# A change to a kernel

A Trainium2 kernel in raw Bass. Each change is traced through the code before it is run; then its result is given, and at the end why.

## The inputs

The reference program's inputs, by name, type and shape:

~~~text
x: float32 [8, 256, 512]
ctx_2048: float32 [8, 256, 512]
L0_xattn_Wh: float32 [4, 128, 128]
L0_xattn_wg_w: float32 [512, 512]
L0_xattn_wo_w: float32 [512, 512]
L0_xattn_gn_gamma: float32 [512]
L0_xattn_gn_beta: float32 [512]
L0_ffn_w1: float32 [1408, 512]
L0_ffn_w2: float32 [512, 1408]
L0_ffn_w3: float32 [1408, 512]
L1_xattn_Wi: float32 [1536, 16]
L1_xattn_bi: float32 [16]
L1_xattn_Wf: float32 [1536, 16]
L1_xattn_bf: float32 [16]
L1_xattn_ln_scale: float32 [512]
L1_ffn_norm_w: float32 [512]
L1_ffn_gate_w: float32 [32, 512]
L1_ffn_w13: float32 [32, 512, 512]
L1_ffn_w2: float32 [32, 256, 512]
L1_ffn_shared_gate_w: float32 [512, 256]
L1_ffn_shared_up_w: float32 [512, 256]
L1_ffn_shared_down_w: float32 [256, 512]
~~~

## The kernel

This version passes the check below. Parts that the changes do not touch are left out, as marked.

~~~python
from contextlib import ExitStack, contextmanager
import numpy as np
import concourse.bass as bass
from concourse import mybir
ALU = mybir.AluOpType
ACT = mybir.ActivationFunctionType
AX = mybir.AxisListType
F32 = mybir.dt.float32
F32R = mybir.dt.float32r
BF16 = mybir.dt.bfloat16
I32 = mybir.dt.int32
U32 = mybir.dt.uint32
ds = bass.ds
P = 128
B, S, D = 8, 256, 512
KD = D // P
CB = S // P
T = B * S
NT = T // P
LN_EPS = 1e-5
# ... lines 21 to 23 left out
F0 = 1408
KF = F0 // P
Q_EPS = 1e-5
ROUND = float(1.5 * 2 ** 23)
NH = 16
# ... lines 29 to 33 left out
NE, TOPK, FI = 32, 4, 256
# ... lines 35 to 38 left out
class Steps:
    def __init__(self, eng, sem):
        self.eng, self.sem, self.n, self.base = eng, sem, 0, 0
    def did(self, ins):
        ins.then_inc(self.sem, 1)
        self.n += 1
    def settle(self):
        self.eng.wait_ge(self.sem, self.base + self.n)
    def then(self, ins):
        self.did(ins)
        self.settle()
    @contextmanager
    def loop(self, lo, hi, per):
        before = self.n
        with self.eng.Fori(lo, hi) as i:
            self.base, self.n = (i - lo) * per + before, 0
            yield i
            assert self.n == per, f"{self.sem}: {self.n} steps in a round"
        self.base, self.n = 0, before + (hi - lo) * per
def shape_constants():
# ... lines 59 to 64 left out
    first = dect[:P].reshape(P, H0 * S)
# ... lines 66 to 70 left out
    before = (r[:, None] < r[None, :]).astype(np.float32)
# ... lines 72 to 77 left out
def program(nc, a, out, upto=99):
    with ExitStack() as top:
        held = [ExitStack(), []]
        def sem(name):
            held[1].append(held[0].enter_context(nc.semaphore(name)))
            return held[1][-1]
        def clear_semaphores():
            with nc.Block() as block:
                @block.gpsimd
                def _(pool):
                    nums = sorted(s.num for s in held[1])
                    runs = [n for n in nums if n - 1 not in nums]
                    for lo in runs:
                        hi = next(n for n in range(lo, 257) if n not in nums)
                        pool.sem_clear(range(lo, hi))
# ... lines 93 to 96 left out
        def psum(st, name, shape, dt=F32):
            return st.enter_context(nc.psum_tensor(name, shape, dt))
        def sbuf(st, name, shape, dt=F32):
            return st.enter_context(nc.sbuf_tensor(name, shape, dt))
        x = sbuf(top, "x_res", [P, NT, D])
        ident = sbuf(top, "ident", [P, P])
        powers = sbuf(top, "powers", [P, 2])
# ... lines 104 to 106 left out
        with ExitStack() as st:
            tern = {n: sbuf(st, f"tern_{n}", [P, KF * D], BF16) for n in ("w1", "w3", "w2")}
            w_mean = sbuf(st, "w_mean", [P, 3])
            raw = sbuf(st, "raw", [P, KF * D])
            with ExitStack() as sr:
                retention(nc, sr, sem, sbuf, psum, a, x, x_rows, ctx_rows, ident, powers, tern, w_mean, raw, upto)
            if upto >= 2:
                bit_ffn(nc, st, sem, sbuf, psum, eo_d, x, ident, powers, tern, w_mean)
        clear_semaphores()
        if upto >= 3:
            with ExitStack() as st:
                mlstm(nc, st, sem, sbuf, psum, scratch_dram, a, x, ctx_rows, ident, powers, upto)
        if upto >= 4:
            with ExitStack() as st:
                experts(nc, st, sem, sbuf, psum, scratch_dram, eo_d, a, x, ident, powers, out)
# ... lines 122 to 129 left out
class Norm:
    def __init__(self, nc, st, sem, sbuf, name, lanes):
        self.nc = nc
        self.st6 = sbuf(st, f"{name}_st6", [P, lanes, 6])
        self.mv = sbuf(st, f"{name}_mv", [P, lanes, 2])
        self.ve = sbuf(st, f"{name}_ve", [P, lanes])
        self.rstd = sbuf(st, f"{name}_rstd", [P, lanes])
        self.var_ready = sem(f"{name}_var_ready")
        self.rstd_ready = sem(f"{name}_rstd_ready")
    def stats(self, steps, sources, eps):
        for c, src in enumerate(sources):
            steps.did(self.nc.vector.bn_stats(self.st6[:, c, :], src))
        steps.settle()
        self.nc.vector.tensor_copy(self.ve[:, 0:1], self.st6[:, 0, 0:1])
        for c in range(len(sources)):
            steps.did(self.nc.vector.bn_aggr(self.mv[:, c, :], self.st6[:, c, :]))
        steps.settle()
        self.nc.vector.tensor_scalar(self.ve[:, 0:len(sources)], self.mv[:, 0:len(sources), 1], eps, None,
                                     ALU.add).then_inc(self.var_ready, 1)
    def power(self, pool, powers, n, lanes):
        pool.wait_ge(self.var_ready, n)
        self.nc.gpsimd.tensor_tensor(self.rstd[:, 0:lanes], self.ve[:, 0:lanes],
                                     powers[:, 0:1].to_broadcast([P, lanes]), ALU.pow).then_inc(self.rstd_ready, 1)
def retention(nc, st, sem, sbuf, psum, a, x, x_rows, ctx_rows, ident, powers, tern, w_mean, raw, upto):
# ... lines 154 to 164 left out
    def load_raw(eng, j, dst):
        src = a[f"L0_ffn_{names[j]}"].rearrange("(j p) d -> p j d", p=P)
        eng.dma_start(dst[:].rearrange("p (j d) -> p j d", j=src.shape[1]), src).then_inc(raw_in[j], 16)
    def abs_sum(act, j, src):
        act.wait_ge(raw_in[j], 16)
        nc.scalar.activation(tern[names[j]][:], src[:], ACT.Abs, accum_out=rsum[:, j:j + 1]).then_inc(abs_done, 1)
    def mean(pool, steps, j):
# ... lines 172 to 175 left out
        nc.gpsimd.tensor_tensor(wrec[:, j:j + 1], m, powers[:, 1:2], ALU.pow).then_inc(mean_ready, 1)
    def ternary(steps, weights, start, n):
        cols = ds(start, n)
        for j, src in weights:
            steps.did(nc.vector.tensor_scalar(src[:, cols], src[:, cols], wrec[:, j:j + 1], ROUND, ALU.mult, ALU.add))
        steps.settle()
        for j, src in weights:
            steps.did(nc.vector.tensor_scalar(src[:, cols], src[:, cols], ROUND, 1.0, ALU.subtract, ALU.min))
        steps.settle()
        for j, src in weights:
            steps.did(nc.vector.tensor_scalar(tern[names[j]][:, cols], src[:, cols], -1.0, None, ALU.max))
    with ExitStack() as sa:
# ... lines 188 to 195 left out
        xn = sbuf(sa, "xn", [P, CB, D])
# ... lines 197 to 200 left out
        norm = Norm(nc, sa, sem, sbuf, "ln0", CB)
# ... lines 202 to 204 left out
        fill_done, dve_step = sem("fill_done"), sem("r_dve_step")
        setup_ps, setup_sb = sem("setup_ps"), sem("setup_sb")
        xn_ready, xt_ps, ct_ps, xt_sb, ct_sb = (sem(n) for n in ("xn_ready", "xt_ps", "ct_ps", "xt_sb", "ct_sb"))
# ... lines 208 to 229 left out
        def _(pool):
            steps = Steps(pool, pool_step)
            nc.gpsimd.memset(zeros[:], 0.0).then_inc(fill_done, 1)
            nc.gpsimd.memset(powers[:, 0:1], -0.5).then_inc(fill_done, 1)
            nc.gpsimd.memset(powers[:, 1:2], -1.0).then_inc(fill_done, 1)
# ... lines 235 to 243 left out
        def _(dve):
            steps = Steps(dve, dve_step)
            def normalise(b, i, u):
# ... lines 247 to 249 left out
                dve.wait_ge(norm.rstd_ready, b + 1)
                for c in range(CB):
                    nc.vector.tensor_scalar(xn[:, c, :], x[:, ds(CB * b + c, 1), :], norm.mv[:, c, 0:1],
                                            norm.rstd[:, c:c + 1], ALU.subtract, ALU.mult).then_inc(xn_ready, 1)
            def copies(b, src_sem, counts, ring_at, dst, done):
                for c in range(CB):
                    dve.wait_ge(src_sem, 2 * b + c + 1)
                    nc.vector.tensor_copy(dst(c), ring[ring_at[c]][:].rearrange("p (k n) -> p k n", n=P)).then_inc(done, 1)
# ... lines 258 to 305 left out
        def _(pe):
# ... lines 307 to 320 left out
            def turn(dst, src, done):
                for k in range(KD):
                    last = nc.tensor.transpose(dst[:, k * P:(k + 1) * P], src[:, k * P:(k + 1) * P], ident[:])
                last.then_inc(done, 1)
            def batch(b, i, u, first=False):
                for c in range(CB):
                    pe.wait_ge(xn_ready, 2 * b + c + 1)
                    if not first:
                        pe.wait_ge(*((q_sb, 2 * b), (v_sb, 2 * b))[c])
                    turn(ring[2 * c], xn[:, c, :], xt_ps)
                    if c == 0:
                        pe.wait_ge(c_in[u], 16 * i + 16)
                    if not first:
                        pe.wait_ge(*((v_sb, 2 * b - 1), (w_sb, 2 * b - 1))[c])
                    turn(ring[2 * c + 1], cx[:, u, c, :], ct_ps)
                for c in range(CB):
                    pe.wait_ge(xt_sb, 2 * b + c + 1)
                    if c == 0 and not first:
# ... lines 339 to 365 left out
            batch(0, 0, 0, first=True)
            batch(1, 0, 1)
            with pe.Fori(1, B // 2) as i:
                batch(2 * i, i, 0)
                batch(2 * i + 1, i, 1)
    with ExitStack() as sb_:
# ... lines 372 to 380 left out
        norm = Norm(nc, sb_, sem, sbuf, "gn", CB)
        wo_in, dve_step = sem("wo_in"), sem("gn_dve_step")
        o_ps, y_ready, y_ps, y_scaled, z_ready, p_ps, x_added = (
            sem(n) for n in ("o_ps", "y_ready", "y_ps", "y_scaled", "z_ready", "p_ps", "x_added"))
# ... lines 385 to 397 left out
        def _(pool):
            steps = Steps(pool, pool_step)
            steps.n = MEAN_STEPS
            with pool.Fori(0, QUIET + 1) as b:
                norm.power(pool, powers, b + 1, CB)
            mean(pool, steps, 1)
            mean(pool, steps, 2)
            with pool.Fori(QUIET + 1, B) as b:
                norm.power(pool, powers, b + 1, CB)
        def pv(b):
            for c in range(CB):
# ... lines 409 to 415 left out
                last.then_inc(o_ps, 1)
        @block.tensor
        def _(pe):
            def batch(b, first=False, final=False):
                for c in range(CB):
                    pe.wait_ge(y_ready, 2 * b + c + 1)
                    if not first:
# ... lines 423 to 428 left out
                for c in range(CB):
                    pe.wait_ge(z_ready, 2 * b + c + 1)
                    if not first:
                        pe.wait_ge(x_added, 2 * b + c - 1)
# ... lines 433 to 438 left out
            batch(0, first=True)
            with pe.Fori(1, B - 1) as b:
# ... lines 441 to 443 left out
        def _(act):
            def batch(b):
                for c in range(CB):
                    act.wait_ge(y_ps, 2 * b + c + 1)
                    for k in range(KD):
                        last = nc.scalar.activation(zt[:, c, k * P:(k + 1) * P], y_bank[c][:, k * P:(k + 1) * P],
                                                    ACT.Identity, bias=bet[:, k:k + 1], scale=gam[:, k:k + 1])
# ... lines 451 to 453 left out
            def rest(lo, hi):
                with act.Fori(lo, hi) as b:
# ... lines 456 to 462 left out
        def _(dve):
            steps = Steps(dve, dve_step)
            def normalise(b):
                dve.wait_ge(o_ps, 2 * b + CB)
                norm.stats(steps, [o_bank[c][:] for c in range(CB)], GN_EPS)
                dve.wait_ge(norm.rstd_ready, b + 1)
                for c in range(CB):
                    nc.vector.tensor_scalar(y[:, c, :], o_bank[c][:], norm.mv[:, c, 0:1], norm.rstd[:, c:c + 1],
                                            ALU.subtract, ALU.mult).then_inc(y_ready, 1)
            def gate(b):
                for c in range(CB):
                    dve.wait_ge(y_scaled, 2 * b + c + 1)
                    z = zt[:, c, :].rearrange("p (k n) -> p k n", n=P)
                    nc.vector.tensor_tensor(z, z, wt[:, :, ds(S * b + c * P, P)], ALU.mult).then_inc(z_ready, 1)
            def residual(b):
                for c in range(CB):
                    dve.wait_ge(p_ps, 2 * b + c + 1)
                    nc.vector.tensor_tensor(x[:, ds(CB * b + c, 1), :], x[:, ds(CB * b + c, 1), :], p_bank[c][:],
                                            ALU.add).then_inc(x_added, 1)
            def batch(b):
                gate(b)
                normalise(b + 1)
                residual(b)
            normalise(0)
            with steps.loop(0, QUIET, 4) as b:
                batch(b)
            dve.wait_ge(mean_ready, 3)
            part = KF * D // (B - 1 - QUIET)
            with steps.loop(QUIET, B - 1, 10) as b:
                batch(b)
                ternary(steps, [(1, raw), (2, raw2)], (b - QUIET) * part, part)
            gate(B - 1)
            residual(B - 1)
def bit_ffn(nc, st, sem, sbuf, psum, eo_d, x, ident, powers, tern, w_mean):
    w1t = sbuf(st, "w1t", [P, KD, F0], BF16)
    w3t = sbuf(st, "w3t", [P, KD, F0], BF16)
    w2t = sbuf(st, "w2t", [P, KF, D], BF16)
    identb = sbuf(st, "identb", [P, P], BF16)
    xn = sbuf(st, "f_xn", [P, D])
    big = sbuf(st, "f_big", [P, 1])
    deq = sbuf(st, "f_deq", [P, 2])
    scl = sbuf(st, "f_scl", [P, 1])
    d13 = sbuf(st, "f_d13", [P, 2, 2])
    xq = sbuf(st, "f_xq", [P, D], BF16)
    xqt = sbuf(st, "f_xqt", [P, KD, P], BF16)
    sil = sbuf(st, "f_silu", [P, F0])
    hid = sbuf(st, "f_hid", [P, F0])
    hq = sbuf(st, "f_hq", [P, F0], BF16)
    hqt = sbuf(st, "f_hqt", [P, KF, P], BF16)
    hbig = sbuf(st, "f_hbig", [P, 1])
    hscl = sbuf(st, "f_hscl", [P, 1])
    hdeq = sbuf(st, "f_hdeq", [P, 2])
    hd2 = sbuf(st, "f_hd2", [P, 2])
    g_bank = psum(st, "g_bank", [P, 3, 512])
    u_bank = psum(st, "u_bank", [P, 3, 512])
    ta = psum(st, "turn_a", [P, 512])
# ... lines 519 to 532 stand in the diff
            for j0 in range(0, KF, KA):
                n = min(KA, KF - j0)
                jobs.append(([tern[src][:, (j0 + j) * D + k * P:(j0 + j) * D + (k + 1) * P] for j in range(n)],
                             dst[:, k, j0 * P:(j0 + n) * P].rearrange("p (j n) -> p j n", n=P)))
    for f0 in range(0, KF, 2):
        n = min(2, KF - f0)
        jobs.append(([tern["w2"][:, m * F0 + (f0 + j) * P:m * F0 + (f0 + j + 1) * P] for j in range(n) for m in range(KD)],
                     w2t[:, f0:f0 + n, :].rearrange("p f (m n) -> p (f m) n", n=P)))
    zero_row = sbuf(st, "f_zero_row", [P, D])
    zero_ready, zeroed = sem("f_zero_ready"), sem("f_zeroed")
    FILLS = 8
    block = st.enter_context(nc.Block())
    @block.sync
    def _(sp):
        sp.wait_ge(zero_ready, 1)
        per = NE * CAP // FILLS
        for n in range(FILLS):
# ... lines 550 to 561 stand in the diff
        for n, (pieces, _) in enumerate(jobs):
            if n >= 2:
                pe.wait_ge(wt_sb[n % 2], n // 2)
            for j, piece in enumerate(pieces):
                last = nc.tensor.transpose((tab, tbb)[n % 2][:, j, :], piece, identb[:])
            last.then_inc(wt_ps, 1)
        for e in range(2):
            pe.wait_ge(wt_sb[e], (len(jobs) + 1 - e) // 2)
# ... lines 570 to 646 stand in the diff
        steps = Steps(dve, dve_step)
        nc.vector.tensor_copy(identb[:], ident[:]).then_inc(idb_ready, 1)
        for n, (pieces, dst) in enumerate(jobs):
# ... lines 650 to 702 stand in the diff
    W = DH + 1
    gate_d = scratch_dram("gate_d", [2, B, NH, S])
    negm_d = scratch_dram("negm_d", [BH, S])
    qt_d = scratch_dram("qt_d", [B, P, KD * S])
    kt_d = scratch_dram("kt_d", [B, P, KD * S])
    g_t = sbuf(st, "g_t", [P, CB, BH])
    floor_t = sbuf(st, "floor_t", [P, CB, BH])
    with ExitStack() as sa:
        wraw = sbuf(sa, "m_wraw", [P, 3 * KD, 2 * NH])
        bias = sbuf(sa, "m_bias", [2 * NH, 1])
        cx = sbuf(sa, "m_cx", [P, 2, CB, D])
        xn = sbuf(sa, "m_xn", [P, CB, D])
        qt = sbuf(sa, "m_qt", [P, 2, KD, S])
        kt = sbuf(sa, "m_kt", [P, 2, KD, S])
        gts = sbuf(sa, "m_gts", [2 * NH, 2, S])
        ring = [psum(sa, f"m_ring{i}", [P, 512]) for i in range(5)]
        norm = Norm(nc, sa, sem, sbuf, "ln2", CB)
        w_in, w_sum = sem("m_w_in"), sem("m_w_sum")
        c_in = [sem(f"m_c_in{u}") for u in range(2)]
        stored = [sem(f"m_stored{u}") for u in range(2)]
        dve_step, xn_ready, xt_ps, ct_ps, xt_sb, ct_sb, g_ps, g_sb = (
            sem("m_" + n) for n in ("dve_step", "xn_ready", "xt_ps", "ct_ps", "xt_sb", "ct_sb", "g_ps", "g_sb"))
        block = sa.enter_context(nc.Block())
        @block.sync
        def _(sp):
            for u in range(2):
                sp.dma_start(cx[:, u], ctx_rows[:, CB * u:CB * u + CB, :]).then_inc(c_in[u], 16)
            for k, n in enumerate(("Wi", "Wf")):
                sp.dma_start(wraw[:, :, k * NH:(k + 1) * NH],
                             a["L1_xattn_" + n].rearrange("(k p) n -> p k n", p=P)).then_inc(w_in, 16)
            for k, n in enumerate(("bi", "bf")):
                sp.dma_start(bias[k * NH:(k + 1) * NH, :],
                             a["L1_xattn_" + n].rearrange("(p o) -> p o", o=1)).then_inc(w_in, 16)
# ... lines 736 to 746 left out
            with sp.Fori(0, B // 2 - 1) as i:
# ... lines 748 to 756 left out
        def _(pool):
            with pool.Fori(0, B) as b:
                norm.power(pool, powers, b + 1, CB)
        @block.vector
        def _(dve):
            steps = Steps(dve, dve_step)
            dve.wait_ge(w_in, 64)
            nc.vector.tensor_tensor(wraw[:, KD:2 * KD, :], wraw[:, KD:2 * KD, :], wraw[:, 2 * KD:3 * KD, :],
                                    ALU.add).then_inc(w_sum, 1)
            def normalise(b):
                norm.stats(steps, [x[:, ds(CB * b + c, 1), :] for c in range(CB)], LN_EPS)
                dve.wait_ge(norm.rstd_ready, b + 1)
                if not isinstance(b, int) or b:
                    dve.wait_ge(xt_ps, 2 * b)
                for c in range(CB):
                    nc.vector.tensor_scalar(xn[:, c, :], x[:, ds(CB * b + c, 1), :], norm.mv[:, c, 0:1],
                                            norm.rstd[:, c:c + 1], ALU.subtract, ALU.mult).then_inc(xn_ready, 1)
            def copies(b, u, i):
                if not isinstance(i, int) or i:
# ... lines 776 to 784 left out
            with steps.loop(1, B // 2 - 1, 8) as i:
# ... lines 786 to 792 left out
        def _(act):
            def batch(b, u, i):
                if not isinstance(i, int) or i:
                    act.wait_ge(stored[u], 64 * i)
                for c in range(CB):
                    act.wait_ge(xt_ps, 2 * b + c + 1)
                    nc.scalar.copy(qt[:, u, :, c * P:(c + 1) * P],
                                   ring[2 * c][:].rearrange("p (k n) -> p k n", n=P)).then_inc(xt_sb, 1)
                act.wait_ge(g_ps, b + 1)
                nc.scalar.activation(gts[:, u, :], ring[4][0:2 * NH, 0:S], ACT.Identity, bias=bias[:]).then_inc(g_sb, 1)
# ... lines 803 to 805 left out
            with act.Fori(1, B // 2) as i:
# ... lines 807 to 809 left out
        def _(pe):
            def batch(b, u, i, first=False):
                for c in range(CB):
                    pe.wait_ge(xn_ready, 2 * b + c + 1)
                    if not first:
                        pe.wait_ge(xt_sb, 2 * b + c - 1)
                    for k in range(KD):
                        last = nc.tensor.transpose(ring[2 * c][:, k * P:(k + 1) * P], xn[:, c, k * P:(k + 1) * P], ident[:])
# ... lines 818 to 820 left out
                    if not first:
# ... lines 822 to 827 left out
                if not first:
# ... lines 829 to 833 left out
                last.then_inc(g_ps, 1)
            pe.wait_ge(w_sum, 1)
            batch(0, 0, 0, first=True)
            batch(1, 1, 0)
            with pe.Fori(1, B // 2) as i:
                for u in range(2):
                    batch(2 * i + u, u, i)
    with ExitStack() as sg:
# ... lines 842 to 844 left out
        i_in, soft_ready, fl_in, dve_step, act_step, g_ready, fl_ready, t_ps, t_sb, negm_ready, negm_out = (
            sem("d_" + n) for n in ("i_in", "soft_ready", "fl_in", "dve_step", "act_step", "g_ready", "fl_ready",
# ... lines 847 to 856 left out
        def _(act):
            steps = Steps(act, act_step)
            act.wait_ge(i_in, 32)
            steps.then(nc.scalar.activation(soft[:], fg[:], ACT.Abs))
            steps.then(nc.scalar.activation(soft[:], soft[:], ACT.Exp, scale=-1.0))
            nc.scalar.activation(soft[:], soft[:], ACT.Ln, bias=1.0).then_inc(soft_ready, 1)
            act.wait_ge(fl_in, 1)
            nc.scalar.activation(fl[:], fl[:], ACT.Exp, scale=-1.0).then_inc(fl_ready, 1)
        @block.vector
        def _(dve):
            steps = Steps(dve, dve_step)
            steps.did(nc.vector.memset(zero[:], 0.0))
            dve.wait_ge(soft_ready, 1)
            steps.then(nc.vector.scalar_tensor_tensor(soft[:], fg[:], 0.0, soft[:], ALU.min, ALU.subtract))
            steps.then(nc.vector.tensor_tensor_scan(cum[:], soft[:], zero[:], 0.0, ALU.add, ALU.add))
            nc.vector.tensor_tensor(g[:], ig[:], cum[:], ALU.subtract).then_inc(g_ready, 1)
            dve.wait_ge(g_ready, 1)
            steps.then(nc.vector.tensor_tensor_scan(m[:], g[:], g[:], -3e38, ALU.max, ALU.max))
            nc.vector.tensor_scalar(negm[:], m[:], -1.0, None, ALU.mult).then_inc(negm_ready, 1)
            nc.vector.tensor_tensor(fl[:], cum[:], m[:], ALU.add).then_inc(fl_in, 1)
# ... lines 877 to 880 left out
        def _(pe):
            for n, (src, ready) in enumerate(((g, g_ready), (fl, fl_ready))):
                pe.wait_ge(ready, 1)
                for c in range(CB):
                    last = nc.tensor.transpose(tg[:, (2 * n + c) * P:(2 * n + c + 1) * P], src[:, c * P:(c + 1) * P], ident[:])
                last.then_inc(t_ps, 1)
    with ExitStack() as sh:
# ... lines 888 to 908 left out
        (fills, dve_step, g_staged, v_staged, masked, d_ready, qk_ps, c_ready, pv_ps, h_sb, h_read, hc_in, hc_ready,
         sq_ready, var_ready, rs_ready, pool_step, x_added) = (
            sem("h_" + n) for n in ("fills", "dve_step", "g_staged", "v_staged", "masked", "d_ready", "qk_ps",
# ... lines 912 to 917 left out
        def after(eng, semaphore, value):
            if not isinstance(value, int) or value > 0:
                eng.wait_ge(semaphore, value)
# ... lines 921 to 948 left out
        def _(pool):
# ... lines 950 to 952 left out
            def centre(b, u):
                pool.wait_ge(hc_in, b + 1)
                nc.gpsimd.tensor_tensor(hb[:, u], hb[:, u], mu[:].unsqueeze(3).to_broadcast([P, CB, NH, DH]),
                                        ALU.subtract).then_inc(hc_ready, 1)
            def finish(b, u):
# ... lines 958 to 964 left out
                nc.gpsimd.tensor_tensor(rs[:].rearrange("p c h -> p (c h)"), var[:].rearrange("p c h -> p (c h)"),
                                        powers[:, 0:1].to_broadcast([P, CB * NH]), ALU.pow).then_inc(rs_ready, 1)
# ... lines 967 to 969 left out
                nc.gpsimd.tensor_tensor(x[:, ds(CB * b, CB), :], x[:, ds(CB * b, CB), :], flat, ALU.add).then_inc(x_added, 1)
# ... lines 971 to 977 left out
        def _(act):
            def stage_g(b, m, u):
                act.wait_ge(ld[u], LOADS * m + LOADS)
                after(act, c_ready, 2 * NG * (b - 1))
                nc.scalar.copy(gst[:, u], g_t[:, :, ds(b * NH, NH)]).then_inc(g_staged, 1)
            def stage_v(b, u):
                nc.scalar.copy(va[:, u, :, :, 0:DH], cx[:, u].rearrange("p c (h e) -> p c h e", e=DH)).then_inc(v_staged, 1)
            def decays(b, k, u):
# ... lines 986 to 994 left out
                last.then_inc(d_ready, 1)
            def take(b, k, u):
# ... lines 997 to 999 left out
                nc.scalar.copy(hr[:, u, :, HG * k:HG * (k + 1), :], pvb[k % 2][:]).then_inc(h_sb, 1)
# ... lines 1001 to 1062 left out
        def _(dve):
            steps = Steps(dve, dve_step)
            dve.wait_ge(cst_in, 32)
            def mask(m, k, u):
                heads = slice(HG * k, HG * (k + 1))
                dve.wait_ge(ld[u], LOADS * m + LOADS)
                nc.vector.tensor_tensor(nm[:, u, heads, 0::2, :], nm[:, u, heads, 0:2, :],
                                        future[:].unsqueeze(1).unsqueeze(1).to_broadcast([P, HG, 2, P]),
                                        ALU.add).then_inc(masked, 1)
            def weigh(b, k):
                n = NG * b + k
                dve.wait_ge(d_ready, n + 1)
                after(dve, pv_ps, n - 1)
                for f in range(2):
                    heads = slice(HH * f, HH * (f + 1))
                    dve.wait_ge(qk_ps, 2 * n + f + 1)
                    nc.vector.scalar_tensor_tensor(cm[:, k % 2, heads], qk[:, heads, 0:3 * P], float(DH) ** -0.5,
                                                   dm[:, k % 2, heads].rearrange("p j c n -> p j (c n)"),
                                                   ALU.mult, ALU.mult).then_inc(c_ready, 1)
            def divide(b, u):
# ... lines 1083 to 1087 left out
                dve.wait_ge(x_added, OPEN + b - 1)
                nc.vector.tensor_tensor(hb[:, u], hr[:, u, :, :, 0:DH], nrm[:].unsqueeze(3).to_broadcast([P, CB, NH, DH]),
                                        ALU.mult).then_inc(h_read, 1)
# ... lines 1091 to 1093 left out
                nc.vector.tensor_scalar(mu[:], mu[:], 1.0 / DH, None, ALU.mult).then_inc(hc_in, 1)
            def variance(b):
# ... lines 1096 to 1098 left out
                nc.vector.tensor_scalar(var[:], var[:], 1.0 / DH, M_EPS, ALU.mult, ALU.add).then_inc(var_ready, 1)
# ... lines 1100 to 1118 left out
def experts(nc, st, sem, sbuf, psum, scratch_dram, eo_d, a, x, ident, powers, out):
# ... lines 1120 to 1131 left out
    def load_w13(eng, e, u):
        eng.dma_start(w13[:, u], a["L1_ffn_w13"][ds(e, 1)].rearrange("e (k p) f -> p (e k) f", p=P)).then_inc(w13_in[u], 16)
    def load_w2(eng, e, u):
        eng.dma_start(w2[:, u], a["L1_ffn_w2"][ds(e, 1)].rearrange("e (k p) f -> p (e k) f", p=P)).then_inc(w2_in[u], 16)
    with ExitStack() as sa:
# ... lines 1137 to 1156 left out
        norm = Norm(nc, sa, sem, sbuf, "ln3", CB)
        (e_in, w_in, gwt_ps, gwt_sb, dve_step, xl_ready, base_ready, ms_ready, me_ready, rr_ready, r_ready, r_free,
         r_ps, rt_sb, l_ps, l_sb, g_ps, u_ps, sil_ready, av_ready, d_ps, added) = (
            sem("e_" + n) for n in ("in", "w_in", "gwt_ps", "gwt_sb", "dve_step", "xl_ready", "base_ready", "ms_ready",
# ... lines 1161 to 1185 left out
        def _(pool):
            pool.sem_inc(base_ready, OPEN)
            with pool.Fori(0, B) as b:
                norm.power(pool, powers, b + 1, CB)
                pool.wait_ge(me_ready, b + 1)
                nc.gpsimd.tensor_tensor(rr[:], me[:], powers[:, 0:1].to_broadcast([P, CB]), ALU.pow).then_inc(rr_ready, 1)
                pool.wait_ge(xl_ready, b + 1)
                xb = x[:, ds(CB * b, CB), :]
                nc.gpsimd.tensor_tensor(xb, xb, xl[:], ALU.add).then_inc(base_ready, 1)
        @block.vector
        def _(dve):
# ... lines 1197 to 1201 left out
            def prepare(b, u):
                norm.stats(steps, [x[:, ds(CB * b + c, 1), :] for c in range(CB)], LN_EPS)
                dve.wait_ge(norm.rstd_ready, b + 1)
                dve.wait_ge(base_ready, OPEN + b)
                for c in range(CB):
                    last = nc.vector.tensor_scalar(xl[:, c, :], x[:, ds(CB * b + c, 1), :], norm.mv[:, c, 0:1],
                                                   norm.rstd[:, c:c + 1], ALU.subtract, ALU.mult)
                last.then_inc(xl_ready, 1)
                dve.wait_ge(ms_ready, CB * b + CB)
                nc.vector.tensor_scalar(me[:], ms[:], 1.0 / D, M_EPS, ALU.mult, ALU.add).then_inc(me_ready, 1)
                dve.wait_ge(rr_ready, b + 1)
                dve.wait_ge(r_free, b + 1)
                dve.wait_ge(r_ps, OPEN + b - 1)
                for c in range(CB):
                    last = nc.vector.scalar_tensor_tensor(r[:, u, c, :], xl[:, c, :], rr[:, c:c + 1], nw[:], ALU.mult, ALU.mult)
                last.then_inc(r_ready, 1)
            def middle(b, u):
                dve.wait_ge(l_ps, b + 1)
                nc.vector.tensor_copy(logits[:, ds(CB * b, CB), :],
                                      lbank[:, 0:CB * NE].rearrange("p (c n) -> p c n", n=NE)).then_inc(l_sb, 1)
                dve.wait_ge(u_ps, OPEN + b + 1)
                dve.wait_ge(sil_ready, OPEN + b + 1)
                dve.wait_ge(d_ps, OPEN + b - 1)
                nc.vector.tensor_tensor(av[:, u], gsil[:], ubank[:], ALU.mult).then_inc(av_ready, 1)
            def residual(b):
                dve.wait_ge(d_ps, OPEN + b + 1)
                dve.wait_ge(base_ready, OPEN + b + 1)
                for c in range(CB):
                    xb = x[:, ds(CB * b + c, 1), :]
                    last = nc.vector.tensor_tensor(xb, xb, dbank[c][:], ALU.add)
                last.then_inc(added, 1)
# ... lines 1233 to 1247 left out
        def _(act):
            def squares(b):
                act.wait_ge(xl_ready, b + 1)
                for c in range(CB):
                    act.wait_ge(ms_ready, CB * b + c) if not (isinstance(b, int) and b == 0 and c == 0) else None
                    nc.scalar.activation(sq[:], xl[:, c, :], ACT.Square, accum_out=ms[:, c:c + 1]).then_inc(ms_ready, 1)
            def turned(b, u):
                act.wait_ge(r_ps, OPEN + b + 1)
                act.wait_ge(u_ps, OPEN + b - 1)
# ... lines 1257 to 1259 left out
            def silu(b):
                act.wait_ge(g_ps, b + 1)
                act.wait_ge(av_ready, OPEN + b)
                nc.scalar.activation(gsil[:], gbank[:], ACT.Silu).then_inc(sil_ready, 1)
            act.sem_inc(sil_ready, OPEN)
# ... lines 1265 to 1277 left out
        def _(pe):
# ... lines 1279 to 1292 left out
            def up(b, u):
                pe.wait_ge(rt_sb, b + 1)
                pe.wait_ge(l_sb, b + 1)
                for c in range(CB):
                    for k in range(KD):
                        last = nc.tensor.matmul(lbank[:, c * NE:(c + 1) * NE], rt[:, u, k, c * P:(c + 1) * P], gwt[:, k, :],
                                                start=k == 0, stop=k == KD - 1)
                last.then_inc(l_ps, 1)
                for bank, wgt, done, freed in ((gbank, sg, g_ps, sil_ready), (ubank, su, u_ps, av_ready)):
                    pe.wait_ge(freed, OPEN + b)
                    for f in range(KI):
                        for k in range(KD):
                            last = nc.tensor.matmul(bank[:, f, :], wgt[:, k, f * P:(f + 1) * P], rt[:, u, k, :],
                                                    start=k == 0, stop=k == KD - 1)
                    last.then_inc(done, 1)
            def down(b, u):
                pe.wait_ge(av_ready, OPEN + b + 1)
                pe.wait_ge(added, b + 1)
                for c in range(CB):
                    for f in range(KI):
                        last = nc.tensor.matmul(dbank[c][:], av[:, u, f, c * P:(c + 1) * P], sd[:, f, :],
                                                start=f == 0, stop=f == KI - 1)
                last.then_inc(d_ps, 1)
# ... lines 1316 to 1327 left out
    with ExitStack() as sr:
# ... lines 1329 to 1347 left out
        lo = sbuf(sr, "rt_lo", [P, NT * TOPK])
        hi = sbuf(sr, "rt_hi", [P, NT * TOPK])
# ... lines 1350 to 1357 left out
        tiles = sbuf(sr, "rt_tiles", [P, NE])
# ... lines 1359 to 1366 left out
        cst_in, dve_step, step2, ex_in, ex_ready, mask_ready, ranked, hot_ready, hot_used, tile_ps = (
            sem("rt_" + n) for n in ("cst_in", "dve_step", "step2", "ex_in", "ex_ready", "mask_ready", "ranked",
# ... lines 1369 to 1400 left out
        def _(dve):
# ... lines 1402 to 1409 left out
            nc.vector.tensor_tensor(ex[:], m8[:, :, 0:TOPK], m8[:, :, 0:1].to_broadcast([P, NT, TOPK]),
                                    ALU.subtract).then_inc(ex_in, 1)
# ... lines 1412 to 1419 left out
            nc.vector.tensor_tensor(maskb[:].rearrange("p (t n) -> p t n", n=NE), mask[:], oh[:, 3], ALU.add).then_inc(mask_ready, 1)
# ... lines 1421 to 1444 left out
            nc.vector.tensor_copy(utile_w[:], utile[:].to_broadcast([P, P])).then_inc(mask_ready, 1)
# ... lines 1446 to 1480 left out
    with ExitStack() as se:
# ... lines 1482 to 1544 left out
        def _(pe):
# ... lines 1546 to 1550 left out
            def up(i, s, e):
                at = ds(e % SPLIT, 1)
                hi, lo = xt[s]
                pe.wait_ge(w13_lo, e + 1)
                pe.wait_ge(xt_lo, 2 * i + s + 1)
                for k in range(KD):
                    nc.tensor.matmul(hbank[s][:], hi[:, k, :], w13p[0][:, at, k, :], start=k == 0, stop=False)
                    nc.tensor.matmul(hbank[s][:], hi[:, k, :], w13p[1][:, at, k, :], start=False, stop=False)
                    last = nc.tensor.matmul(hbank[s][:], lo[:, k, :], w13p[0][:, at, k, :], start=False, stop=k == KD - 1)
                last.then_inc(h_ps, 1)
# ... lines 1561 to 1565 left out
            def down(i, s, e, between=None):
                at = ds(e % SPLIT, 1)
                hi, lo = avt[s]
                pe.wait_ge(w2_lo, e + 1)
                pe.wait_ge(at_hi, 2 * i + s + 1)
                pe.wait_ge(eo_sb, OPEN + 2 * i + s - 1)
                for f in range(KI):
                    nc.tensor.matmul(obank[s][:], hi[:, f, :], w2p[0][:, at, f, :], start=f == 0, stop=False)
                    nc.tensor.matmul(obank[s][:], hi[:, f, :], w2p[1][:, at, f, :], start=False, stop=False)
                    if between and f == 0:
                        between()
                pe.wait_ge(at_lo, 2 * i + s + 1)
                for f in range(KI):
                    last = nc.tensor.matmul(obank[s][:], lo[:, f, :], w2p[0][:, at, f, :], start=False, stop=f == KI - 1)
                last.then_inc(eo_ps, 1)
# ... lines 1581 to 1597 left out
            first = experts_of(0)
# ... lines 1599 to 1604 left out
        def _(act):
            def turned(i, s):
                act.wait_ge(xt_ps, OPEN + 2 * i + s + 1)
                nc.scalar.copy(xt[s][0][:], xbank[s][:].rearrange("p (k n) -> p k n", n=P)).then_inc(xt_hi, 1)
            def silu(i, s):
                act.wait_ge(h_ps, 2 * i + s + 1)
                act.wait_ge(av_ready, OPEN + 2 * i + s - 1)
                nc.scalar.activation(gs[s][:], hbank[s][:, 0:FI], ACT.Silu).then_inc(gs_ready, 1)
            def turned_act(i, s):
                act.wait_ge(at_ps, OPEN + 2 * i + s + 1)
                act.wait_ge(eo_ps, OPEN + 2 * i + s - 1)
                nc.scalar.copy(avt[s][0][:], abank[s][:].rearrange("p (f n) -> p f n", n=P)).then_inc(at_hi, 1)
# ... lines 1617 to 1622 left out
            with act.Fori(0, n + 1) as i:
# ... lines 1624 to 1629 left out
                for s in range(2):
                    act.wait_ge(eo_ps, OPEN + 2 * i + s + 1)
                    act.wait_ge(eo_out[s], 16 * i + 16)
                    nc.scalar.copy(eo[s][:], obank[s][:]).then_inc(eo_sb, 1)
# ... lines 1634 to 1639 left out
        def _(dve):
# ... lines 1641 to 1659 left out
            def gated(i, s):
                dve.wait_ge(gs_ready, 2 * i + s + 1)
                dve.wait_ge(at_ps, OPEN + 2 * i + s - 1)
                nc.vector.tensor_tensor(av[s][:], gs[s][:], hbank[s][:, FI:2 * FI], ALU.mult).then_inc(av_ready, 1)
# ... lines 1664 to 1682 left out
    with ExitStack() as sc:
# ... lines 1684 to 1688 left out
        sx_ready, dve_step, y_ready, y_free = (sem("c_" + n) for n in ("sx_ready", "dve_step", "y_ready", "y_free"))
# ... lines 1690 to 1706 left out
        def _(dve):
            steps = Steps(dve, dve_step)
            dve.sem_inc(y_ready, 2)
            with steps.loop(0, NT // 2, 2 * (TOPK - 1)) as i:
                for u in range(2):
# ... lines 1712 to 1714 left out
                    for k in range(TOPK):
                        ins = nc.vector.scalar_tensor_tensor(
# ... lines 1717 to 1748 left out
~~~

## The check

Each version is built for the chip and then run in the instruction-level simulator with its race detector on. The run must end, and the outputs must be finite and agree with the reference within bounds. A version can fail by a data race, a semaphore race, a deadlock, NaN or inf, wrong values, a read of memory that it has not written, or a refusal by the build. The simulator fills memory that was never written with NaN and refuses most reads of bytes that still belong to an earlier tile.

## Change 1, to the kernel above

~~~diff
--- before.py
+++ after.py
@@ -519,14 +519,20 @@
     tb = psum(st, "turn_b", [P, 512])
     tab, tbb = (t[:].bitcast(BF16).rearrange("p (k n) -> p k n", n=P) for t in (ta, tb))
     KA = 8
+    nmr = sbuf(st, "f_nmr", [P, 1])
+    nmean = sbuf(st, "f_nmean", [P, 1])
+    minus = sbuf(st, "f_minus", [P, 1])
+    round_up = sbuf(st, "f_round", [P, 1])
     norm = Norm(nc, st, sem, sbuf, "ln1", 1)
-    dve_step, act_step = sem("f_dve_step"), sem("f_act_step")
+    dve_step = sem("f_dve_step")
     idb_ready = sem("f_identb")
     wt_ps = sem("f_wt_ps")
     wt_sb = [sem("f_wt_sb_even"), sem("f_wt_sb_odd")]
-    xq_ready, xqt_ps, xqt_sb, g_ps, u_ps, sil_ready, u_used, hq_ready, hta_ps, htb_ps, hta_sb, htb_sb, o_ps, x_added = (
-        sem("f_" + n) for n in ("xq_ready", "xqt_ps", "xqt_sb", "g_ps", "u_ps", "sil_ready", "u_used", "hq_ready",
-                                "hta_ps", "htb_ps", "hta_sb", "htb_sb", "o_ps", "x_added"))
+    (round_ready, nmean_ready, nmr_ready, xn_ready, xs_ready, xa_ready, d_ready, xq_ready, xqt_ps, xqt_sb, g_ps, u_ps, sil_ready, u_used,
+     hs_ready, ha_ready, hq_ready, hta_ps, htb_ps, hta_sb, htb_sb, o_ps, x_added) = (
+        sem("f_" + n) for n in ("round_ready", "nmean_ready", "nmr_ready", "xn_ready", "xs_ready", "xa_ready", "d_ready", "xq_ready",
+                                "xqt_ps", "xqt_sb", "g_ps", "u_ps", "sil_ready", "u_used", "hs_ready", "ha_ready",
+                                "hq_ready", "hta_ps", "htb_ps", "hta_sb", "htb_sb", "o_ps", "x_added"))
     jobs = []
     for src, dst in (("w1", w1t), ("w3", w3t)):
         for k in range(KD):
@@ -550,12 +556,45 @@
             sp.dma_start(eo_d[n * per:(n + 1) * per, :].rearrange("(p q) d -> p q d", p=P),
                          zero_row[:].unsqueeze(1).to_broadcast([P, per // P, D])).then_inc(zeroed, 16)
         sp.wait_ge(zeroed, 16 * FILLS)
+    def after(eng, semaphore, value):
+        if not isinstance(value, int) or value > 0:
+            eng.wait_ge(semaphore, value)
+    def tiles(eng, first, middle, last):
+        first(0, 0)
+        first(1, 1)
+        with eng(0, NT // 2 - 3) as i:
+            middle(2 * i + 2, 0)
+            middle(2 * i + 3, 1)
+        for t in range(NT - 4, NT):
+            last(t, t % 2)
     @block.gpsimd
     def _(pool):
         nc.gpsimd.memset(zero_row[:], 0.0).then_inc(zero_ready, 1)
-        norm.power(pool, powers, 1, 1)
-        with pool.Fori(1, NT) as t:
+        nc.gpsimd.memset(round_up[:], ROUND).then_inc(round_ready, 1)
+        nc.gpsimd.memset(minus[:], -1.0).then_inc(round_ready, 1)
+        pool.wait_ge(round_ready, 2)
+        def scales(t, par):
+            pool.wait_ge(xs_ready, t + 1)
+            after(pool, u_used, t - 1)
+            nc.gpsimd.tensor_tensor(d13[:, par], deq[:, par:par + 1].to_broadcast([P, 2]), w_mean[:, 0:2],
+                                    ALU.mult).then_inc(d_ready, 1)
+        def moments(t):
             norm.power(pool, powers, t + 1, 1)
+            after(pool, xn_ready, t)
+            nc.gpsimd.tensor_tensor(nmean[:], norm.mv[:, 0, 0:1], minus[:], ALU.mult).then_inc(nmean_ready, 1)
+            pool.wait_ge(norm.rstd_ready, t + 1)
+            pool.wait_ge(nmean_ready, t + 1)
+            nc.gpsimd.tensor_tensor(nmr[:], nmean[:], norm.rstd[:, 0:1], ALU.mult).then_inc(nmr_ready, 1)
+        def tile(t, par):
+            if not isinstance(t, int) or t + 1 < NT:
+                scales(t + 1, 1 - par)
+            if not isinstance(t, int) or t + 3 < NT:
+                moments(t + 3)
+        moments(0)
+        moments(1)
+        scales(0, 0)
+        moments(2)
+        tiles(pool.Fori, tile, tile, tile)
     @block.tensor
     def _(pe):
         pe.wait_ge(idb_ready, 1)
@@ -570,77 +609,101 @@
         def turn_x(t):
             pe.wait_ge(xq_ready, t + 1)
             for k in range(KD):
-                last = nc.tensor.transpose(tbb[:, k, :], xq[:, k * P:(k + 1) * P], identb[:])
+                last = nc.tensor.transpose(tbb[:, KD + k, :], xq[:, k * P:(k + 1) * P], identb[:])
             last.then_inc(xqt_ps, 1)
-        def up(t, first=False):
-            pe.wait_ge(xqt_sb, t + 1)
-            for bank, wgt, done, freed in ((g_bank, w1t, g_ps, sil_ready), (u_bank, w3t, u_ps, u_used)):
-                if not first:
-                    pe.wait_ge(freed, t)
-                for n in range(3):
-                    lo, hi = 512 * n, min(512 * n + 512, F0)
-                    for k in range(KD):
-                        last = nc.tensor.matmul(bank[:, n, 0:hi - lo], xqt[:, k, :], wgt[:, k, lo:hi],
-                                                start=k == 0, stop=k == KD - 1)
+        def up(bank, wgt, done, chunks):
+            for n in chunks:
+                lo, hi = 512 * n, min(512 * n + 512, F0)
+                for k in range(KD):
+                    last = nc.tensor.matmul(bank[:, n, 0:hi - lo], xqt[:, k, :], wgt[:, k, lo:hi],
+                                            start=k == 0, stop=k == KD - 1)
+            if done:
                 last.then_inc(done, 1)
-        def down(t):
+        def turn_h(t):
             pe.wait_ge(hq_ready, t + 1)
+            after(pe, x_added, t)
             for k in range(KF):
                 last = nc.tensor.transpose(tab[:, k, :] if k < KA else tbb[:, k - KA, :], hq[:, k * P:(k + 1) * P], identb[:])
                 if k == KA - 1:
                     last.then_inc(hta_ps, 1)
             last.then_inc(htb_ps, 1)
+        def down(t):
             pe.wait_ge(hta_sb, t + 1)
             pe.wait_ge(htb_sb, t + 1)
             for k in range(KF):
                 last = nc.tensor.matmul(ta[:], hqt[:, k, :], w2t[:, k, :], start=k == 0, stop=k == KF - 1)
             last.then_inc(o_ps, 1)
+        def tile(t, par):
+            first = isinstance(t, int) and t == 0
+            pe.wait_ge(xqt_sb, t + 1)
+            after(pe, sil_ready, t)
+            up(g_bank, w1t, g_ps, range(3))
+            after(pe, u_used, t)
+            up(u_bank, w3t, None, range(2))
+            if not first:
+                turn_h(t - 1)
+            up(u_bank, w3t, u_ps, range(2, 3))
+            if not isinstance(t, int) or t + 1 < NT:
+                turn_x(t + 1)
+            if not first:
+                down(t - 1)
         turn_x(0)
-        up(0, first=True)
-        turn_x(1)
-        up(1)
-        down(0)
-        turn_x(2)
-        with pe.Fori(2, NT - 1) as t:
-            up(t)
-            pe.wait_ge(x_added, t - 1)
-            down(t - 1)
-            turn_x(t + 1)
-        up(NT - 1)
-        for t in (NT - 2, NT - 1):
-            pe.wait_ge(x_added, t)
-            down(t)
+        tiles(pe.Fori, tile, tile, tile)
+        turn_h(NT - 1)
+        down(NT - 1)
     @block.scalar
     def _(act):
         for n, (pieces, dst) in enumerate(jobs):
             if n % 2:
                 act.wait_ge(wt_ps, n + 1)
                 nc.scalar.copy(dst, (tab, tbb)[n % 2][:, 0:len(pieces), :]).then_inc(wt_sb[n % 2], 1)
+        def normal(t):
+            act.wait_ge(nmr_ready, t + 1)
+            after(act, xq_ready, t)
+            nc.scalar.activation(xn[:], x[:, ds(t, 1), :].rearrange("p o d -> p (o d)"), ACT.Identity,
+                                 bias=nmr[:], scale=norm.rstd[:, 0:1]).then_inc(xn_ready, 1)
+        def grid_x(t):
+            act.wait_ge(xs_ready, t + 1)
+            act.wait_ge(xn_ready, t + 1)
+            nc.scalar.activation(xn[:], xn[:], ACT.Identity, bias=round_up[:], scale=scl[:]).then_inc(xa_ready, 1)
+        def grid_h(t):
+            act.wait_ge(hs_ready, t + 1)
+            nc.scalar.activation(hid[:], hid[:], ACT.Identity, bias=round_up[:], scale=hscl[:]).then_inc(ha_ready, 1)
         def copy_x(t):
             act.wait_ge(xqt_ps, t + 1)
-            nc.scalar.copy(xqt[:], tbb[:, 0:KD, :]).then_inc(xqt_sb, 1)
-        def silu(t, d):
+            nc.scalar.copy(xqt[:], tbb[:, KD:2 * KD, :]).then_inc(xqt_sb, 1)
+        def silu(t, par):
             act.wait_ge(g_ps, t + 1)
-            if not isinstance(t, int) or t:
-                act.wait_ge(u_used, t)
+            act.wait_ge(d_ready, t + 1)
+            after(act, u_used, t)
             nc.scalar.activation(sil[:], g_bank[:].rearrange("p n f -> p (n f)")[:, 0:F0], ACT.Silu,
-                                 scale=d).then_inc(sil_ready, 1)
+                                 scale=d13[:, par, 0:1]).then_inc(sil_ready, 1)
         def copy_h(t):
             act.wait_ge(hta_ps, t + 1)
             nc.scalar.copy(hqt[:, 0:KA, :], tab[:, 0:KA, :]).then_inc(hta_sb, 1)
             act.wait_ge(htb_ps, t + 1)
             nc.scalar.copy(hqt[:, KA:KF, :], tbb[:, 0:KF - KA, :]).then_inc(htb_sb, 1)
+        def tile(t, par):
+            inner = not isinstance(t, int)
+            if inner or t:
+                grid_h(t - 1)
+            if inner or t + 2 < NT:
+                normal(t + 2)
+            silu(t, par)
+            if inner or t + 2 < NT:
+                grid_x(t + 2)
+            if inner or t:
+                copy_h(t - 1)
+            if inner or t + 1 < NT:
+                copy_x(t + 1)
+        act.wait_ge(round_ready, 2)
+        normal(0)
+        grid_x(0)
         copy_x(0)
-        silu(0, d13[:, 0, 0:1])
-        copy_x(1)
-        with act.Fori(0, NT // 2 - 1) as i:
-            for u in range(2):
-                t = 2 * i + 1 + u
-                silu(t, d13[:, (1 + u) % 2, 0:1])
-                copy_h(t - 1)
-                copy_x(t + 1)
-        silu(NT - 1, d13[:, (NT - 1) % 2, 0:1])
-        copy_h(NT - 2)
+        normal(1)
+        grid_x(1)
+        tiles(act.Fori, tile, tile, tile)
+        grid_h(NT - 1)
         copy_h(NT - 1)
     @block.vector
     def _(dve):
@@ -650,53 +713,66 @@
             if n % 2 == 0:
                 dve.wait_ge(wt_ps, n + 1)
                 nc.vector.tensor_copy(dst, (tab, tbb)[n % 2][:, 0:len(pieces), :]).then_inc(wt_sb[n % 2], 1)
-        def quantise(src, bigs, scale, step, products, dst, done):
+        def spread(src, bigs, step, scale, ready):
             steps.then(nc.vector.tensor_reduce(bigs[:], src[:], AX.X, ALU.max, apply_absolute_value=True))
-            steps.then(nc.vector.tensor_scalar(bigs[:], bigs[:], Q_EPS, None, ALU.max))
-            steps.did(nc.vector.tensor_scalar(step, bigs[:], 1.0 / 127.0, None, ALU.mult))
-            steps.then(nc.vector.reciprocal(scale[:], bigs[:]))
-            steps.did(nc.vector.tensor_scalar(scale[:], scale[:], 127.0, None, ALU.mult))
-            for dst_p, mean in products:
-                steps.did(nc.vector.tensor_scalar(dst_p, step, mean, None, ALU.mult))
-            steps.settle()
-            steps.then(nc.vector.tensor_scalar(src[:], src[:], scale[:], ROUND, ALU.mult, ALU.add))
+            steps.then(nc.vector.tensor_scalar(step, bigs[:], Q_EPS, 1.0 / 127.0, ALU.max, ALU.mult))
+            nc.vector.reciprocal(scale[:], step).then_inc(ready, 1)
+        def integers(dst, src, done):
             nc.vector.tensor_scalar(dst[:], src[:], ROUND, 127.0, ALU.subtract, ALU.min).then_inc(done, 1)
-        def prepare(t, par):
-            row = x[:, ds(t, 1), :]
-            norm.stats(steps, [row], LN_EPS)
-            dve.wait_ge(norm.rstd_ready, t + 1)
-            steps.then(nc.vector.tensor_scalar(xn[:], row, norm.mv[:, 0, 0:1], norm.rstd[:, 0:1],
-                                               ALU.subtract, ALU.mult))
-            if not isinstance(t, int) or t:
-                dve.wait_ge(xqt_ps, t)
-            quantise(xn, big, scl, deq[:, par:par + 1],
-                     [(d13[:, par, 0:1], w_mean[:, 0:1]), (d13[:, par, 1:2], w_mean[:, 1:2])], xq, xq_ready)
+        def moments(t):
+            after(dve, xn_ready, t)
+            norm.stats(steps, [x[:, ds(t, 1), :]], LN_EPS)
+        def spread_x(t, par):
+            dve.wait_ge(xn_ready, t + 1)
+            after(dve, d_ready, t - 1)
+            after(dve, xa_ready, t)
+            spread(xn, big, deq[:, par:par + 1], scl, xs_ready)
+        def integers_x(t):
+            dve.wait_ge(xa_ready, t + 1)
+            after(dve, xqt_ps, t)
+            integers(xq, xn, xq_ready)
         def hidden(t, par):
             dve.wait_ge(u_ps, t + 1)
             dve.wait_ge(sil_ready, t + 1)
-            if not isinstance(t, int) or t:
-                dve.wait_ge(hq_ready, t)
+            after(dve, hq_ready, t)
             nc.vector.scalar_tensor_tensor(hid[:], u_bank[:].rearrange("p n f -> p (n f)")[:, 0:F0],
                                            d13[:, par, 1:2], sil[:], ALU.mult, ALU.mult).then_inc(u_used, 1)
             dve.wait_ge(u_used, t + 1)
-            if not isinstance(t, int) or t:
-                dve.wait_ge(htb_ps, t)
-            quantise(hid, hbig, hscl, hdeq[:, par:par + 1], [(hd2[:, par:par + 1], w_mean[:, 2:3])], hq, hq_ready)
+            spread(hid, hbig, hdeq[:, par:par + 1], hscl, hs_ready)
+            steps.did(nc.vector.tensor_scalar(hd2[:, par:par + 1], hdeq[:, par:par + 1], w_mean[:, 2:3], None, ALU.mult))
+        def integers_h(t):
+            dve.wait_ge(ha_ready, t + 1)
+            after(dve, htb_ps, t)
+            integers(hq, hid, hq_ready)
         def residual(t, par):
             dve.wait_ge(o_ps, t + 1)
             row = x[:, ds(t, 1), :]
             nc.vector.scalar_tensor_tensor(row, ta[:], hd2[:, par:par + 1], row, ALU.mult, ALU.add).then_inc(x_added, 1)
-        prepare(0, 0)
-        prepare(1, 1)
-        hidden(0, 0)
-        with steps.loop(0, NT // 2 - 1, 36) as i:
-            for u in range(2):
-                t = 2 * i + 1 + u
-                prepare(t + 1, u)
-                hidden(t, 1 - u)
-                residual(t - 1, u)
-        hidden(NT - 1, 1)
+        def tile(t, par):
+            inner = not isinstance(t, int)
+            if inner or t >= 2:
+                steps.settle()
+                residual(t - 2, par)
+            if inner or t:
+                integers_h(t - 1)
+            if inner or t + 2 < NT:
+                spread_x(t + 2, par)
+            if inner or t + 3 < NT:
+                moments(t + 3)
+            hidden(t, par)
+            if inner or t + 2 < NT:
+                integers_x(t + 2)
+        moments(0)
+        spread_x(0, 0)
+        moments(1)
+        integers_x(0)
+        spread_x(1, 1)
+        moments(2)
+        integers_x(1)
+        tiles(lambda lo, hi: steps.loop(lo, hi, 14), tile, tile, tile)
+        steps.settle()
         residual(NT - 2, 0)
+        integers_h(NT - 1)
         residual(NT - 1, 1)
 def mlstm(nc, st, sem, sbuf, psum, scratch_dram, a, x, ctx_rows, ident, powers, upto):
     BH = B * NH
~~~

### Trace

1. The diff, hunk by hunk.
 - Allocations: four [P,1] tiles `f_nmr`, `f_nmean`, `f_minus`, `f_round`. `act_step` goes, and nine semaphores come (`round_ready`, `nmean_ready`, `nmr_ready`, `xn_ready`, `xs_ready`, `xa_ready`, `d_ready`, `hs_ready`, `ha_ready`).
 - Helpers `after` and `tiles`.
 - Pool: memsets, `scales` (`d13`), `moments` (`rstd`, `nmean`, `nmr`).
 - PE: `turn_x` moves to `tbb` slots KD..2KD-1; `down` is split into `turn_h` and `down`; the order in a tile is new.
 - ACT: `normal`, `grid_x` (both on `xn`), `grid_h` (on `hid`), a new tile order.
 - DVE: `spread`, `integers`, `moments`, a residual two tiles late, 14 steps a round.

2. Trip counts. NT = 2048/128 = 16. `tiles` runs t = 0 and 1, then i = 0..4 gives t = 2..11, then 12..15. Every tile runs once, and the parity passed equals t % 2. DVE steps per tile: `spread_x` 2, `moments` 2 (one bn_stats, one bn_aggr), `hidden` 2 + 1. That is 7, or 14 for a round of two, so the assertion holds.

3. Space and operands. The tiles add a few bytes per partition. The Pool additions are memsets and `tensor_tensor` on SBUF only. The ACT additions use [P,1] `bias` and `scale`, which an ACTIVATE accepts. `round_up` and `minus` are written by Pool; ACT and Pool both wait for `round_ready` 2 before reading them. Nothing is refused here.

4. Could Pool overwrite `rstd` while ACT `normal(t-1)` reads it? `norm.power` stands before `after(pool, xn_ready, t)`. However, it waits for `var_ready` t+1, and DVE `moments(t)` begins with `after(dve, xn_ready, t)`. So `normal(t-1)` has finished. The same chain protects `mv`, `ve` and `nmr`: `xn_ready` t implies `nmr_ready` t, which follows `rstd_ready` t and `nmean_ready` t.

5. The `xn` cycle. `normal(t)` waits for `nmr_ready` t+1 and `xq_ready` t, so `integers_x(t-1)` has read. `spread_x(t)` waits for `xn_ready` t+1. `grid_x(t)` waits for `xs_ready` t+1, raised by the reciprocal, which follows a settled reduce. `integers_x(t)` waits for `xa_ready` t+1. `scl` is rewritten only after `xa_ready` t. Each handoff of `xn` carries a wait.

6. `d13` and `deq`. `scales(t)` waits for `u_used` t-1, so `hidden(t-2)` is done; that had waited for `sil_ready` t-1, so `silu(t-2)` has read too. `spread_x(t)` waits for `d_ready` t-1 before overwriting the `deq` column that `scales(t-2)` read. For `hid` and `hscl`, `hidden(t)` waits for `hq_ready` t, which follows `ha_ready` t. `hd2` is settled before `residual(t-2)`.

7. Is there a cycle of waits? By hand: `moments(0)` gives var 1, Pool nmr 1, `normal(0)` xn 1, `spread_x(0)` xs 1, `grid_x(0)` xa 1, `integers_x(0)` xq 1, PE `xqt_ps` 1, ACT `xqt_sb` 1. `moments(1)` needs xn 1; `normal(1)` needs nmr 2 and xq 1. At t = 0 ACT issues `normal(2)`, `silu(0)`, `grid_x(2)`, `copy_x(1)`; DVE `hidden(0)` has u_ps 1 and sil 1. At t = 1 `grid_h(0)` has hs 1, DVE `integers_h(0)` raises hq 1, PE `turn_h(0)` goes on, and u_ps 2 follows. At t = 2 `residual(0)` needs o_ps 1 from `down(0)`, which needs only `copy_h(0)`. A middle trip, t = 6, repeats this with x_added 5 before `turn_h(5)`. At t = 15 `turn_h(14)` and `down(14)` run, then `turn_h(15)` waits for x_added 15, raised by `residual(14)` in the DVE tail before `integers_h(15)`. No cycle appears.

8. Values. The scale is now the reciprocal of max(|x|, Q_EPS)/127, equal up to rounding. ACT adds ROUND after one fused rounding, and the Trainium skill states scale and bias are a single fused multiply-add. The subtraction of ROUND and the cap at 127 stay. Only rounding ties could move.

9. PSUM bank of `ta`. `turn_h(t)` waits for x_added t, so `residual(t-1)` has read `ta`. `down(t)` waits for `hta_sb` t+1 before writing over `tab`. `g_bank` is held by `sil_ready` t, `u_bank` by `u_used` t. These close.

10. PSUM bank of `tb`. It is one 512-word fp32 bank with two tenants: h pieces in slots 0..2 and x pieces, now in slots 4..7. First direction: does `turn_h(t-1)` write while ACT `copy_x(t)` reads? PE waited for `xqt_sb` t+1 at the head of the tile. Ordered.

11. Other direction: does `turn_x(t+1)` write while ACT `copy_h(t-1)` reads `tbb[:, 0:KF - KA, :]`? PE in tile 1 issues `turn_h(0)`, four matmuls of `up(u_bank, w3t, u_ps, range(2, 3))`, `turn_x(2)`, then `down(0)`. The wait for `htb_sb` sits in `down`, after `turn_x`. `turn_x(2)` waits only for `xq_ready` 3. That comes from `integers_x(2)` in DVE tile 0, after `xa_ready` 3 from `grid_x(2)`, which ACT issued in its tile 0, before `copy_h(0)`. So nothing makes PE wait for `copy_h(0)`. In the opposite sense `copy_h(0)` waits only for `hta_ps` 1 and `htb_ps` 1, raised before `turn_x(2)`. The two are unordered.

12. Do disjoint columns save it? The Trainium skill's PSUM page says a TensorE write and a ScalarE read of one bank and quadrant at the same time collide, disjoint columns included, and that guarding must go by bank, not address. Both accesses cover all 128 partitions of `tb`. The removed code ran `htb_sb` in `down` before `turn_x`, so the guard existed and the reordering loses it.

13. Is overlap plausible in time? ACT first copies 1024 columns of `tab`, about a microsecond, then reads `tbb`; PE needs only four 384-column matmuls before `turn_x`. The write falls in or near the read window. The pattern recurs for t = 1..14.

14. Forecast. Waits, counts, values and SBUF handoffs close. The remaining fault is the unordered pair on bank `tb`, present from tile 1 on every schedule as a missing order. The forecast is a data race of the PSUM bank kind; the doubt is whether the detector treats disjoint columns of a bank as a conflict.

Verdict before the run: it fails with a data race (chance of passing: 24 in 100).

### Result

The version failed with a data race.

~~~text
PsumBankConflict: PSUM bank conflict (core 0): Activation READ(turn_b) and the earlier PE WRITE(turn_b) both use PSUM bank 7, partitions 0-31, and nothing orders them: the earlier instruction is PE instruction #918 and engine Activation is only synchronized with PE instructions through #910.
Prior Instruction I-1612 :  PE Matmult out=[dt.bfloat16@turn_b_set+896:[[1024, 128], [1, 128]]] in=[dt.bfloat16@identb_set:[[128, 128], [1, 128]], dt.bfloat16@f_xq_set+384:[[512, 128], [1, 128]]] start_tensor_calc=True stop_tensor_calc=True is_transpose=True tile_size=(128, 128) tile_position=(0, 0)  update:S[f_xqt_ps]++1
Current Instruction I-2078 : ACT TensorCopy wait:S[f_htb_ps]>=1 out=[dt.bfloat16@f_hqt_set+1024:[[1408, 128], [1, 384]]] in=[dt.bfloat16@turn_b_set:[[1024, 128], [1, 384]]]  update:S[f_htb_sb]++1
~~~

## Trying a fix

Step 11 found it: PE #918 is the last transpose of `turn_x(2)`, at `turn_b` offset 896, and the ACT read is `copy_h(0)`, synchronized only through #910, the end of `turn_h(0)`. `turn_x` must wait for the matching `htb_sb` before writing `turn_b`.

~~~diff
--- before.py
+++ after.py
@@ -609,4 +609,5 @@
         def turn_x(t):
             pe.wait_ge(xq_ready, t + 1)
+            after(pe, htb_sb, t - 1)
             for k in range(KD):
                 last = nc.tensor.transpose(tbb[:, KD + k, :], xq[:, k * P:(k + 1) * P], identb[:])
~~~

`turn_x(t+1)` now follows `copy_h(t-1)` in every tile, and the first two turns need no wait. The new risk is a deadlock: `copy_h(t-1)` stands behind `silu(t)` and `grid_x(t+2)`, but these need `g_ps` t+1 and `xs_ready` t+3, neither of which depends on `turn_x(t+1)`. No count or space changes. A second fault may remain behind the first, though the other handoffs were traced closed. Chance of passing: 86 in 100.

The patched version passed the check.

The run confirms that the added `htb_sb` wait orders the pair and brings no deadlock; the patched version was not run on a chip. It cures the fault: PE holds `turn_x(t + 1)` until `copy_h(t - 1)` has read the bank. Given up is the overlap of those two, while the new tile order stays.

## Why change 1 failed

The deciding rule, in the Trainium skill's PSUM page, goes by bank and quadrant, not address, so disjoint columns of `tb` do not separate the two accesses. In the passing kernel `down(t - 1)`, with its `htb_sb` wait, came before `turn_x(t + 1)`. On a chip, an overlap in time raises `PSUM_COLLISION` and mostly gives wrong read data; whether the two overlap there is not run.

The trace in hindsight. The forecast was right, and by the right cause; steps 11 and 12 decided it, and both hold. The doubt left in step 14, whether disjoint columns of one bank count as a conflict, is settled: they do. Step 13's timing is an estimate; the checker objects to the missing order, so the result does not test it. No second fault showed. Step 7's finding that the waits form no cycle is borne out: the patched version keeps all those waits, adds one, and runs to its end. Its passing shows that the values stay within the bounds, but step 8 is inexact: the fused multiply-add rounds once, after `ROUND` is added, and `normal` also rounds the row otherwise than the removed subtract-then-multiply, so values near a tie, not only ties, could move.

To carry over. When a reordering moves a PSUM access past a wait, check for each access by another engine to the same bank and quadrant that some chain of waits still orders the two, even where the columns are disjoint.
